# A change to a kernel

A Trainium2 kernel in raw Bass. Each change is traced through the code before it is run; then its result is given, and at the end why.

## The inputs

From the reference program:

~~~python
kernel_name = 'mk_seq_preln_d2_jaxref_r8_3e2ecb'
~~~

The reference program's inputs, by name, type and shape:

~~~text
L0_attn_inputs: float32 [4, 512, 128]
L0_attn_A: float32 [128]
L0_attn_BC: float32 [128, 128]
L0_ffn_wqkv: float32 [2, 128, 1536]
L0_ffn_q_scale: float32 [2, 64]
L0_ffn_k_scale: float32 [2, 64]
L0_ffn_wo: float32 [2, 512, 128]
L0_ffn_ln_g: float32 [2, 128]
L0_ffn_ln_b: float32 [2, 128]
L0_ffn_w1: float32 [2, 128, 682]
L0_ffn_b1: float32 [2, 682]
L0_ffn_w2: float32 [2, 341, 128]
L0_ffn_b2: float32 [2, 128]
L1_attn_Wq: float32 [128, 128]
L1_attn_bq: float32 [128]
L1_attn_Wk: float32 [128, 128]
L1_attn_bk: float32 [128]
L1_attn_Wv: float32 [128, 1024]
L1_attn_bv: float32 [1024]
L1_attn_gamma: float32 [128]
L1_attn_beta: float32 [128]
L1_ffn_gate_w: float32 [128, 32]
L1_ffn_shared_gate_w: float32 [128, 256]
L1_ffn_shared_up_w: float32 [128, 256]
L1_ffn_shared_down_w: float32 [256, 128]
L1_ffn_routed_gate_w: float32 [32, 128, 256]
L1_ffn_routed_up_w: float32 [32, 128, 256]
L1_ffn_routed_down_w: float32 [32, 256, 128]
~~~

## The kernel

This version passes the check below. Parts that the changes do not touch are left out, as marked.

~~~python
import concourse.bass as bass
from concourse import mybir
from contextlib import ExitStack
FP = mybir.dt.float32
BF = mybir.dt.bfloat16
I32 = mybir.dt.int32
U32 = mybir.dt.uint32
ALU = mybir.AluOpType
ACT = mybir.ActivationFunctionType
AX = mybir.AxisListType
P = 128
BATCH, SEQ = 4, 512
TOK = BATCH * SEQ
NT = SEQ // P
TILES = TOK // P
# ... lines 16 to 33 left out
EXP, INTER = 32, 256
IC = INTER // P
SLOT_TILES = TILES + EXP - 1
# ... lines 37 to 53 left out
def build(nc, A, out):
    with ExitStack() as ctx:
# ... lines 56 to 59 left out
        region_a = sb("region_a", [P, EXP * 2 * INTER])
        region_d = sb("region_d", [P, EXP * IC * P + 88])
# ... lines 62 to 74 left out
        ZEROS = 4 * ROW
        zeros = part(region_a, ZEROS)
# ... lines 77 to 90 left out
        xr = sb("xr", [P, TILES, P])
# ... lines 92 to 140 left out
        att = y[1]
        ones_f = sb("ones_f", [P, EXP])
        sel = sb("sel", [P, 2, 2 * (VG + 1)])
        ones_row = hT[1][0:NSH, 320:320 + P // 2].bitcast(BF)
        gate_w = hT[1][:, 384:384 + EXP]
# ... lines 146 to 154 left out
        wgu = region_a[:, :].rearrange("p (e n) -> p e n", e=EXP)
        wd = region_d[:, 0:EXP * IC * P].rearrange("p (e c n) -> p e c n", e=EXP, c=IC)
        rows_m = region_b[:, half_st:half_st + TILES * ROW].rearrange("p (t c) -> p t c", t=TILES)
# ... lines 158 to 161 left out
        consts, tri_f = region_r[:, 768:896 + TILES], region_r[:, 896 + TILES:1024 + TILES]
        tri = region_r[:, 1040:1104].bitcast(BF)
        ones_b = region_r[:, 1104:1168].bitcast(BF)
        slot_id = region_r[:, 1168:1168 + AHEAD].bitcast(U32)
        hot = region_r[:, 1184:1440].bitcast(BF).rearrange("p (t e) -> p t e", t=TILES)
        silu_s = qk_f
        act_s = [region_b[:, at:at + 1024].rearrange("p (c t) -> p c t", c=IC) for at in (5120, 9344)]
        y_g = region_b[:, 0:2048].rearrange("p (t c) -> p t c", t=TILES)
        m1, m2 = region_r[:, 2048:2560], region_r[:, 2560:3072]
        m3 = region_r[0:1, 3072:3072 + (LOOP_TILES + AHEAD) * EXP]
# ... lines 172 to 175 left out
        act_r = [region_r[:, 6400 + i * INTER:6400 + (i + 1) * INTER] for i in range(2)]
        actT = [region_r[:, 6912 + i * INTER:6912 + (i + 1) * INTER] for i in range(2)]
        ys = [region_r[:, 7424 + i * P:7424 + (i + 1) * P] for i in range(AHEAD)]
        warm2 = hT[1][:, 448:449]
        rmax, rev2, esc, score, slot_f = (region_b[:, 8608 + i * TILES:8608 + (i + 1) * TILES] for i in range(5))
        slot_i = region_b[:, 8688:8704].bitcast(U32)
        ntile, incl, base_e = (region_b[:, 8704 + i * EXP:8704 + (i + 1) * EXP] for i in range(3))
        exp_of_f = region_b[0:1, 8800:8800 + LOOP_TILES + AHEAD]
        exp_of = region_b[0:1, 8864:8864 + LOOP_TILES + AHEAD].bitcast(I32)
        xs_dram = nc.dram_tensor("xs_dram", (SLOT_ROWS, ROW), FP).ap()
        y_dram = nc.dram_tensor("y_dram", (AHEAD + TOK, P), FP).ap()
        base_c = region_r[:, 0:NT * 2 * DH].rearrange("p (t z d) -> p t z d", t=NT, z=2)
        base_s = region_r[:, 512:1024].rearrange("p (t z d) -> p t z d", t=NT, z=2)
        scales = region_r[:, 1024:1024 + LAYERS * 4 * DH].rearrange("p (l c z d) -> p l c z d", l=LAYERS, c=2, z=2)
        mask_f = region_r[:, 2048:2048 + 2 * P].rearrange("p (m k) -> p m k", m=2)
        ps = ctx.enter_context(nc.psum_tensor("ps", [P, 8 * BANK], FP))
        def bank(n, width=BANK, of=1):
            return ps[:, n * BANK:n * BANK + width * of]
        S = {n: sem(n) for n in (
            "x_in", "small_in", "warm", "ones_f", "w_in", "tabs", "idn", "zero_p",
            "ln_turn", "norm_turn", "v_turn", "ln_stats", "ln_mv", "ln_eps", "ln_rstd", "ln_out",
            "xnT_mm", "scanned", "bc_mm", "x1", "yT_mm", "hT_lo", "hT_hi",
            "qk_mm", "v_mm", "squared", "ssq", "ssq_c", "length", "root", "newton", "rnormed", "normed", "rot_a", "rot_bb", "rotated",
            "v_sb", "qkT_mm", "qkT_sb", "s_mm", "smax", "diffed", "pT_mm", "exped", "o_mm",
            "o_rec", "o_norm", "oT_mm", "oT_sb", "wo_mm", "y_att", "hs_top", "based_y", "based", "hnT_mm", "hnT_sb",
            "up_mm", "gelued", "acted", "down_mm", "y_out", "stored")}
        v_off_in = [sem(f"v_off_in{s}") for s in range(2)]
        hs_in = [sem(f"hs_in{s}") for s in range(2)]
        T = {n: sem("l1_" + n) for n in (
            "w_in", "wv_in", "wv", "q_bias", "vv", "ones_row", "zero", "ones", "xn_mm", "xn_sb", "qk_mm", "v_mm", "v_sb", "part", "rest", "parts", "stored",
            "d_mm", "mx", "ms_mm", "ms_part", "ms_sb", "f_mm", "ex", "pv", "at_sb", "sel_mm", "rec", "att", "x3")}
        st_in = [sem(f"l1_st_in{i}") for i in range(3)]
        sh_in = [sem(f"l1_sh_in{i}") for i in range(3)]
        M = {n: sem("moe_" + n) for n in (
            "zeros", "zeroed", "w_gu", "w_d", "w_in", "w_gate", "lg_used", "tri", "hT_mm", "hT_sb", "logits", "step", "rmax", "esc", "hot",
            "rank_mm", "slots", "scaled", "up_mm", "silu", "acted", "down_mm", "x4s", "scattered",
            "sp_turn", "pool_turn", "ids", "xT_mm", "xT_sb", "gu_mm", "r_silu", "r_act", "actT_mm", "actT_sb", "y_mm", "y_sb", "x4")}
        xs_in = [sem(f"moe_xs_in{i}") for i in range(AHEAD)]
        gathered = [sem(f"moe_gathered{i}") for i in range(BATCH)]
        ys_out = [sem(f"moe_ys_out{i}") for i in range(AHEAD)]
        block = ctx.enter_context(nc.Block())
        def experts(engine, step):
            for r in range(AHEAD):
                step(0, r, False)
            with engine.Fori(1, PASSES - 1) as i:
                for r in range(AHEAD):
                    step(i, r, False)
            for r in range(AHEAD):
                step(PASSES - 1, r, True)
        def l1_steps():
            n = BATCH * 16
            for what, b in (("stat", 0), ("stat", 1), ("apply", 0), ("pre", 0), ("qk", 0), ("split", 0), ("load", 0),
                            ("apply", 1), ("sums", 0), ("val", 0), ("pre", 1), ("stat", 2), ("qk", 1), ("val", 1),
                            ("split", 1), ("load", 1), ("apply", 2), ("pre", 2)):
                yield what, b, 0
            early = {0: (("stat", 3),), 1: (("qk", 2),), 3: (("val", 2), ("apply", 3)), 4: (("split", 2),),
                     5: (("load", 2),), 8: (("pre", 3),), 10: (("qk", 3),), 12: (("split", 3),)}
            late = {17: (("load", 3), ("val", 3)), 50: (("rstat", 0),), 52: (("rapply", 0), ("rstat", 1)),
                    53: (("rpre", 0),), 54: (("rapply", 1), ("rstat", 2)), 55: (("rpre", 1), ("route", 0)),
                    57: (("rapply", 2), ("route", 1)), 58: (("rpre", 2), ("scale", 0)),
                    60: (("route", 2), ("scale", 1)), 62: (("scale", 2),)}
            for m in range(LEAD):
                yield "max", m // 16, m % 16
                if m == 16:
                    yield "shift", 0, 0
                for what, b in early.get(m, ()):
                    yield what, b, 0
            for g in range(n):
                yield "probs", g // 16, g % 16
                m = g + LEAD
                if m < n:
                    yield "max", m // 16, m % 16
                if m % 16 == 0 and 16 < m <= n:
                    yield "shift", m // 16 - 1, 0
                if g % 16 == 1 and g > 16:
                    yield "end", g // 16 - 1, 0
# ... lines 252 to 259 stand in the diff
            return 2 + 2 * (n % 2) if n >= SHARED_EARLY else l1_bank["s_up", n // IC, n % IC]
        l1_bank, turn = {}, 0
        for what, b, i in l1_steps():
            if what in ("pre", "qk", "val", "max", "shift", "probs", "rpre", "route", "s_up"):
                l1_bank[what, b, i] = 2 * (turn % 3)
                turn += 1
        def unit(l, s):
            return 2 * l + s
        def ut(l, s, t):
            return 4 * unit(l, s) + t
        UT = 2 * NT
        NU, NUT = 2 * LAYERS, UT * LAYERS
        NLN = 2 + 2 * LAYERS
        def ln_ffn(l, s):
            return 2 + 2 * l + s
        def norms(it, n):
            return it * NLN + max(n + BATCH, 0) + 1
        def z_pad(v):
            return v[:, :, :, :].rearrange("p t h g -> p (t h g)")
        def xr_tiles(it, s):
            return xr[:, bass.ds(it * (2 * NT) + s * NT, NT), :]
        @block.sync
        def _(sp):
            sp.dma_start(xr[:, :, :], A["x"].rearrange("(t p) c -> p t c", p=P)).then_inc(S["x_in"], 16)
            loads = [(a_col[:, :], A["a"]), (bc_w[:, :], A["bc"]), (base_c, A["tab_c"]), (base_s, A["tab_s"]),
                     (mask_f, A["mask"]), (ln_gb[:, :, :], A["ln_gb"]), (b1[:, :, :, :], A["b1"])]
            for dst, src in loads:
                sp.dma_start(dst, src).then_inc(S["small_in"], 16)
            sp.dma_start(scales, A["scales"].partition_broadcast(P)).then_inc(S["small_in"], 16)
            sp.dma_start(b2[:, :, :], A["b2"].partition_broadcast(P)).then_inc(S["small_in"], 16)
            for l in range(LAYERS):
                sp.dma_start(wqkv[l], A["wqkv"][l, :, :]).then_inc(S["w_in"], 16)
                sp.dma_start(wo[l], A["wo"][l, :, :].rearrange("(c p) n -> p c n", p=P)).then_inc(S["w_in"], 16)
                sp.dma_start(w1[l], A["w1"][l, :, :, :, :]).then_inc(S["w_in"], 16)
                sp.dma_start(w2[l][0:HW], A["w2"][l, :, :, :].rearrange("c p n -> p c n")).then_inc(S["w_in"], 16)
            for dst, src in ((wq, A["wq"]), (wk, A["wk"]), (gb1[:, :], A["gb1"]), (bqk[:, :], A["bqk"]),
                             (sel[:, :, :], A["sel"])):
                sp.dma_start(dst, src).then_inc(T["w_in"], 16)
            sp.wait_ge(M["zeros"], 1)
            n_z = SLOT_ROWS // P * ROW // ZEROS
            sp.dma_start(xs_dram.rearrange("(p r) c -> p (r c)", p=P).rearrange("p (n z) -> p n z", z=ZEROS),
                         zeros.unsqueeze(1).to_broadcast([P, n_z, ZEROS])).then_inc(M["zeroed"], 16)
# ... lines 302 to 317 left out
            def ones_under(k):
                rows = kst[k][KS:KS + NSH, :, :].rearrange("p h (n t) -> p (h n) t", t=P)
                sp.dma_start(rows, ones_row.unsqueeze(1).to_broadcast([NSH, H1 * NT, P])).then_inc(T["ones"], 16)
# ... lines 321 to 323 left out
            sp.dma_start(gate_w, A["gate"]).then_inc(M["w_gate"], 16)
            sp.wait_ge(M["zeroed"], 16)
            gu_chunks = [("gu", 2 * c) for c in range(EXP // 2)]
            chunks = gu_chunks[:14] + [("down", 8 * c) for c in range(4)] + gu_chunks[14:]
            for what, b, i in l1_steps():
                k, g = b % 3, 16 * b + i
                if what == "probs" and g % 3 == 1 and chunks:
# ... lines 331 to 335 left out
                    if kind == "gu":
                        sp.dma_start(wgu[:, e0:e0 + 2, :], A["wgu"][:, e0:e0 + 2, :]).then_inc(M["w_gu"], 16)
                    else:
                        sp.dma_start(wd[:, e0:e0 + 8, :, :], A["wd"][:, e0:e0 + 8, :, :]).then_inc(M["w_d"], 16)
                if what == "probs" and g == 48:
                    sp.wait_ge(T["f_mm"], 48)
                    for dst, src in ((consts, A["consts"]), (tri_f, A["tri"]), (sg, A["sg"]), (su, A["su"]),
                                     (sd, A["sd"].rearrange("(c p) n -> p c n", p=P))):
                        sp.dma_start(dst, src).then_inc(M["w_in"], 16)
# ... lines 345 to 367 left out
            sp.wait_ge(M["scattered"], 16 * TILES)
# ... lines 369 to 397 left out
        def _(pool):
# ... lines 399 to 401 left out
            g.memset(zeros, 0.0).then_inc(M["zeros"], 1)
# ... lines 403 to 409 left out
            def power(it, n):
                pool.wait_ge(S["ln_mv"], norms(it, n + 1))
                g.tensor_tensor(var_eps[n % 2][:, :], mv[n % 2][:, :, 1], eps[:, 0:NT], ALU.add).then_inc(S["ln_eps"], 1)
# ... lines 413 to 424 left out
            with pool.Fori(0, PAIRS) as it:
                for s in range(2):
                    power(it, s)
                for l in range(LAYERS):
# ... lines 429 to 433 left out
                    def refine(u):
                        n = UT * l + u
                        pool.wait_ge(S["root"], after(it, NUT, n + 1))
                        g.tensor_tensor(newton, root, root, ALU.mult).then_inc(S["newton"], 1)
                        pool.wait_ge(S["newton"], after(it, 3 * NUT, 3 * n + 1))
                        g.tensor_tensor(newton, newton, ssum_c[:, :], ALU.mult).then_inc(S["newton"], 1)
                        pool.wait_ge(S["newton"], after(it, 3 * NUT, 3 * n + 2))
                        pool.sem_inc(S["norm_turn"], 1)
                        g.tensor_scalar(newton, newton, -0.5, 1.5, ALU.mult, ALU.add).then_inc(S["newton"], 1)
                        pool.wait_ge(S["newton"], after(it, 3 * NUT, 3 * n + 3))
                        g.tensor_tensor(rnorm[:, :], newton, root, ALU.mult).then_inc(S["rnormed"], 1)
                    def rotate_half(u, half):
# ... lines 446 to 448 left out
                        tab = tab_s[:, l, t, :, half * 32:half * 32 + 32].unsqueeze(2).to_broadcast([P, 2, HEADS, 32])
                        g.tensor_tensor(dst, src, tab, ALU.mult).then_inc(S["rot_bb"], 1)
# ... lines 451 to 462 left out
                    for s in range(2):
# ... lines 464 to 466 left out
                        bb = b2[:, l, :].unsqueeze(1).to_broadcast([P, NT, P])
                        last = g.tensor_tensor(ybase[:, :, :], y[s][:, :, :], bb, ALU.add)
                        if l == LAYERS - 1:
                            last.then_inc(S["based_y"], 1)
                            pool.wait_ge(S["based_y"], after(it, 2, s + 1))
                            last = g.tensor_tensor(ybase[:, :, :], ybase[:, :, :], xr_tiles(it, s), ALU.add)
                        last.then_inc(S["based"], 1)
            pool.wait_ge(S["y_out"], after(PAIRS, NU, 0))
            for what, b, i in l1_steps():
                if what == "stat":
                    n = b
                    pool.wait_ge(S["ln_mv"], norms(PAIRS, n + 1))
                    g.tensor_tensor(var_eps[n % 2][:, :], mv[n % 2][:, :, 1], eps[:, 0:NT], ALU.add).then_inc(T["vv"], 1)
                    pool.wait_ge(T["vv"], 2 * b + 1)
                    g.tensor_tensor(var_eps[n % 2][:, :], var_eps[n % 2][:, :], eps[:, 0:NT], ALU.mult).then_inc(T["vv"], 1)
                    pool.wait_ge(T["vv"], 2 * b + 2)
                    g.tensor_tensor(var_eps[n % 2][:, :], var_eps[n % 2][:, :], mv[n % 2][:, :, 1], ALU.add).then_inc(S["ln_eps"], 1)
                    pool.wait_ge(S["ln_eps"], norms(PAIRS, n + 1))
                    g.tensor_tensor(rstd[n % 2][:, :], var_eps[n % 2][:, :], neg_half[:, 0:NT], ALU.pow).then_inc(S["ln_rstd"], 1)
                if (what, b) == ("stat", 0):
                    g.memset(ones_row, 1.0).then_inc(T["ones_row"], 1)
                    for k in range(3):
                        if k == 2:
                            pool.wait_ge(M["zeroed"], 16)
# ... lines 491 to 494 left out
                if what == "split":
                    for z in range(2):
                        pool.wait_ge(T["part"], 4 * b + z + 1)
                        g.tensor_tensor(qk_f[z], qk_f[z], part_of(z, 0), ALU.subtract).then_inc(T["rest"], 1)
# ... lines 499 to 501 left out
                if what == "rstat":
# ... lines 503 to 505 left out
            pool.wait_ge(M["zeroed"], 16)
            for t in range(TILES):
# ... lines 508 to 531 left out
        def _(a):
# ... lines 533 to 537 left out
            with a.Fori(0, PAIRS) as it:
                for l in range(LAYERS):
# ... lines 540 to 546 left out
                    def heads_sb(u):
                        s, t, n = u // NT, u % NT, UT * l + u
                        a.wait_ge(S["qkT_mm"], after(it, NUT, n + 1))
                        cols = slice(t * P, (t + 1) * P)
                        kcols = slice(WIN + t * P, WIN + (t + 1) * P)
# ... lines 552 to 603 left out
            a.wait_ge(T["w_in"], 5 * 16)
            a.wait_ge(T["q_bias"], 1)
            for what, b, i in l1_steps():
# ... lines 607 to 622 left out
                if what == "split":
                    for z in range(2):
                        a.wait_ge(T["rest"], 2 * b + z + 1)
# ... lines 626 to 635 left out
                if (what, i) == ("probs", 10) or what == "end":
                    hg = int(what == "end")
# ... lines 638 to 641 left out
                if what == "route":
                    a.wait_ge(M["rmax"], b + 1)
                    act_(esc[:, b * NT:(b + 1) * NT], rmax[:, b * NT:(b + 1) * NT], ACT.Exp, scale=-1.0).then_inc(M["esc"], 1)
                if what == "s_up":
                    silu(IC * b + i)
                if what == "rpre":
                    a.wait_ge(M["hT_mm"], b + 1)
                    act_(hT_m[:, b * SEQ:(b + 1) * SEQ], bank(l1_bank[what, b, i]), ACT.Copy).then_inc(M["hT_sb"], 1)
# ... lines 650 to 677 left out
        def _(v):
# ... lines 679 to 693 left out
            def norm_apply(it, n, src, dst):
                v.wait_ge(S["ln_mv"], norms(it, n + 1))
                v.wait_ge(S["ln_rstd"], norms(it, n + 1))
                for t in range(NT):
                    last = d.tensor_scalar(dst[:, t, :], src[:, t, :], mv[n % 2][:, t, 0:1],
                                           rstd[n % 2][:, t:t + 1],
                                           ALU.subtract, ALU.mult)
# ... lines 701 to 711 left out
            def scan(b):
# ... lines 713 to 715 left out
                d.tensor_tensor_scan(hT_scan[b % 2], a_col[:, 0:1].to_broadcast([P, SEQ]), bank(6 + b % 2), 0.0,
                                     ALU.mult, ALU.add).then_inc(S["scanned"], 1)
            def recurrence_out(b):
                v.wait_ge(S["bc_mm"], after(0, 0, b + 1))
                d.tensor_tensor(x_of(b), x_of(b), bank(2 + b % 2).rearrange("p (t c) -> p t c", t=NT),
                                ALU.add).then_inc(S["x1"], 1)
            def tables():
                for m in range(2):
                    d.tensor_copy(mask_b[:, m, :], mask_f[:, m, :])
                for l in range(LAYERS):
                    for z in range(2):
                        d.tensor_tensor(tab_c[:, l, :, z, :], base_c[:, :, z, :],
                                        scales[:, l, 0, z, :].unsqueeze(1).to_broadcast([P, NT, DH]), ALU.mult)
                        last = d.tensor_tensor(tab_s[:, l, :, z, :], base_s[:, :, z, :],
                                               scales[:, l, 1, z, :].unsqueeze(1).to_broadcast([P, NT, DH]), ALU.mult)
# ... lines 731 to 751 left out
            with v.Fori(0, PAIRS) as it:
# ... lines 753 to 756 left out
                for l in range(LAYERS):
# ... lines 758 to 760 left out
                    def squares_sum(u):
                        v.wait_ge(S["squared"], after(it, NUT, UT * l + u + 1))
                        d.tensor_reduce(ssum[:, :], sq.rearrange("p (h d) -> p h d", d=DH), AX.X, ALU.add)\
                         .then_inc(S["ssq"], 1)
                    def normalise(u):
# ... lines 766 to 770 left out
                        d.tensor_tensor(qn[n % 2].rearrange("p (h d) -> p h d", d=DH), qk.rearrange("p (h d) -> p h d", d=DH),
                                        rnorm[:, :].unsqueeze(2).to_broadcast([P, 2 * HEADS, DH]), ALU.mult)\
# ... lines 773 to 778 left out
                    def scale_cos(u):
# ... lines 780 to 782 left out
                        d.tensor_tensor(rot[u % HEADS_LAG].rearrange("p (z h d) -> p z h d", z=2, h=HEADS),
                                        qn[n % 2].rearrange("p (z h d) -> p z h d", z=2, h=HEADS),
                                        tab_c[:, l, t, :, :].unsqueeze(2).to_broadcast([P, 2, HEADS, DH]), ALU.mult)\
                         .then_inc(S["rot_a"], 1)
                    def rotate(u):
# ... lines 788 to 790 left out
                        d.tensor_tensor(rot[u % HEADS_LAG], rot[u % HEADS_LAG], rotb[n % 2], ALU.add).then_inc(S["rotated"], 1)
                    def scores_out(u):
# ... lines 793 to 798 left out
                        d.tensor_tensor(sdiff[n % 2], sc, smx[n % 2][:, :].unsqueeze(2).to_broadcast([P, HEADS, P]),
                                        ALU.subtract).then_inc(S["diffed"], 1)
                    def o_out(u):
# ... lines 802 to 807 left out
                        d.tensor_tensor(o_sb[s][:, t, :].rearrange("p (b h d) -> p b h d", b=2, h=4), ob[:, :, :, 0:DH],
                                        orec[n % 2][:, :, :].unsqueeze(3).to_broadcast([P, 2, 4, DH]), ALU.mult)\
                         .then_inc(S["o_norm"], 1)
                    def y_att(s):
                        v.wait_ge(S["wo_mm"], after(it, NU, unit(l, s) + 1))
                        d.tensor_tensor(y[s][:, :, :], y[s][:, :, :], bank(2 + s).rearrange("p (t c) -> p t c", t=NT),
                                        ALU.add).then_inc(S["y_att"], 1)
# ... lines 815 to 821 left out
                    def gated_l0(m):
# ... lines 823 to 825 left out
                        d.scalar_tensor_tensor(out=act[m // HC][:, m % HC, :], in0=ps[0:HW, b0 * BANK:(b0 + 1) * BANK],
                                               scalar=b1[:, l, 0, m % HC:m % HC + 1], in1=gel[:, :], op0=ALU.add,
                                               op1=ALU.mult).then_inc(S["acted"], 1)
                    def y_out(s):
# ... lines 830 to 832 left out
                        d.tensor_tensor(dst, ybase[:, :, :], bank(2 + s).rearrange("p (t c) -> p t c", t=NT),
                                        ALU.add).then_inc(S["y_out"], 1)
# ... lines 835 to 850 left out
                            scores_out(0)
                        if u + 2 < UT:
                            inverse(u + 2)
                        rotate(u)
                    scores_out(1)
                    for u in range(UT):
                        if u + 2 < UT:
                            scores_out(u + 2)
                        o_out(u)
                    y_att(0)
                    hs_stats(0)
                    y_att(1)
                    norm_apply(it, ln_ffn(l, 0), hs[0], hs[0])
                    hs_stats(1)
                    norm_apply(it, ln_ffn(l, 1), hs[1], hs[1])
                    for m in range(2 * HC):
                        gated_l0(m)
                    y_out(0)
                    y_out(1)
            steps = [0]
            def link(ins):
                steps[0] += 1
                ins.then_inc(M["step"], 1)
                v.wait_ge(M["step"], steps[0])
            def choose(b, at):
                def te(x):
                    return x.rearrange("p (t e) -> p t e", t=NT)
                tiles = slice(b * NT, (b + 1) * NT)
                n, lg = NT * EXP, te(ps[:, at:at + NT * EXP])
                top = rmax[:, tiles]
                if b == 0:
                    v.wait_ge(M["w_in"], 5 * 16)
                    d.memset(ones_b, 1.0)
                    d.tensor_copy(tri, tri_f).then_inc(M["tri"], 1)
                d.tensor_reduce(top, lg, AX.X, ALU.max).then_inc(M["rmax"], 1)
                v.wait_ge(M["rmax"], b + 1)
                d.tensor_tensor(te(m1[:, 0:n]), lg, top.unsqueeze(2).to_broadcast([P, NT, EXP]), ALU.is_equal)\
                 .then_inc(M["lg_used"], 1)
                v.wait_ge(M["lg_used"], b + 1)
                link(d.tensor_tensor(te(m2[:, 0:n]), te(m1[:, 0:n]),
                                     consts[:, 0:EXP].unsqueeze(1).to_broadcast([P, NT, EXP]), ALU.mult))
                link(d.tensor_reduce(rev2[:, tiles], te(m2[:, 0:n]), AX.X, ALU.max))
                d.tensor_tensor(hot[:, tiles, :], te(m2[:, 0:n]), rev2[:, tiles].unsqueeze(2).to_broadcast([P, NT, EXP]),
                                ALU.is_equal).then_inc(M["hot"], 1)
                v.wait_ge(M["hot"], b + 1)
            def scale_rows(b):
                tiles = slice(b * NT, (b + 1) * NT)
                sc = score[:, tiles]
                v.wait_ge(M["esc"], b + 1)
                link(d.tensor_scalar(sc, esc[:, tiles], 1.0, None, ALU.add))
                link(d.reciprocal(sc, sc))
                v.wait_ge(M["hT_mm"], b + 1)
                d.tensor_copy(rows_m[:, tiles, P:ROW], consts[:, P + b * NT:P + (b + 1) * NT].unsqueeze(2))
                d.tensor_tensor(h_m[:, tiles, :], h_m[:, tiles, :], sc.unsqueeze(2).to_broadcast([P, NT, P]), ALU.mult)\
                 .then_inc(M["scaled"], 1)
            def gate_s(n):
                b, c = n // IC, n % IC
                v.wait_ge(M["silu"], n + 1)
                if b >= 2 and c == 0:
                    v.wait_ge(M["down_mm"], b - 1)
                at = up_banks(n) + 1
                d.tensor_tensor(act_s[b % 2][:, c, :], silu_s[n % 2], bank(at), ALU.mult).then_inc(M["acted"], 1)
            def add_s(b):
                v.wait_ge(M["down_mm"], b + 1)
                xb = xr[:, b * NT:(b + 1) * NT, :]
                d.tensor_tensor(xb, xb, bank(6).rearrange("p (t c) -> p t c", t=NT), ALU.add).then_inc(M["x4s"], 1)
            v.wait_ge(T["w_in"], 5 * 16)
            d.tensor_scalar(bqk[:, 0:1], bqk[:, 0:1], DK ** -0.5, None, ALU.mult).then_inc(T["q_bias"], 1)
            for what, b, i in l1_steps():
                xb = xr[:, b * NT:(b + 1) * NT, :]
                if what == "stat":
                    norm_stats(PAIRS, b, xb)
                if what == "apply":
                    if b:
                        v.wait_ge(T["xn_mm"], b)
                    norm_apply(PAIRS, b, xb, z1)
                if what == "sums":
                    v.wait_ge(T["wv_in"], 32)
                    d.tensor_reduce(wvg, wv_raw.rearrange("p (c j) -> p c j", j=GRP), AX.X, ALU.add)
                    d.tensor_reduce(bvg, bv_raw.rearrange("p (c j) -> p c j", j=GRP), AX.X, ALU.add).then_inc(T["wv"], 1)
                if what == "val":
# ... lines 932 to 935 left out
                    d.tensor_tensor(v1[b % 3][:, :, :, 0:VG], bank(l1_bank[what, b, i]).rearrange("p (t h g) -> p t h g", t=NT, h=H1),
                                    bvg.rearrange("p (h g) -> p h g", h=H1).unsqueeze(1).to_broadcast([P, NT, H1, VG]),
                                    ALU.add).then_inc(T["v_sb"], 1)
# ... lines 939 to 956 left out
                if what == "end":
# ... lines 958 to 962 left out
                    d.tensor_tensor(att[:, :, :].rearrange("p t c -> p (t c)").rearrange("p (b j g) -> p b j g", b=2, j=16),
                                    o[:, :, :, 0:VG], arec[:, :, :].unsqueeze(3).to_broadcast([P, 2, 16, VG]), ALU.mult)\
                     .then_inc(T["att"], 1)
                    v.wait_ge(T["att"], b + 1)
                    xb = xr[:, b * NT:(b + 1) * NT, :]
                    d.tensor_tensor(xb, xb, att[:, :, :], ALU.add).then_inc(T["x3"], 1)
                if what == "rstat":
                    v.wait_ge(T["x3"], b + 1)
                    norm_stats(PAIRS, BATCH + b, xb)
                if what == "rapply":
                    if b == 0:
                        v.wait_ge(T["f_mm"], 32)
                        v.wait_ge(T["xn_mm"], BATCH)
                    norm_apply(PAIRS, BATCH + b, xb, h_m[:, b * NT:(b + 1) * NT, :])
                if what == "s_up":
                    gate_s(IC * b + i)
                if what == "s_down":
                    add_s(b)
                if what == "scale":
                    scale_rows(b)
                if what == "route":
                    v.wait_ge(M["logits"], b + 1)
                    choose(b, l1_bank[what, b, i] * BANK)
            def te(x):
                return x.rearrange("p (t e) -> p t e", t=TILES)
            v.wait_ge(M["rank_mm"], 1)
            cnt = bank(1)[:, 0:EXP]
            link(d.tensor_tensor(m1.rearrange("p (e k) -> p e k", e=EXP), cnt.unsqueeze(2).to_broadcast([P, EXP, TILES]),
                                 consts[:, EXP:EXP + TILES].unsqueeze(1).to_broadcast([P, EXP, TILES]), ALU.is_gt))
            link(d.tensor_reduce(ntile, m1.rearrange("p (e k) -> p e k", e=EXP), AX.X, ALU.add))
# ... lines 993 to 999 stand in the diff
            scale_rows(BATCH - 1)
            for n in range(SHARED_EARLY, SHARED_EARLY + IC):
                gate_s(n)
            add_s(SHARED_EARLY // IC)
            nst = LOOP_TILES + AHEAD
            m3v = m3.rearrange("p (j e) -> p j e", e=EXP)
            link(d.tensor_tensor(m3v, consts[0:1, EXP + TILES:EXP + TILES + nst].unsqueeze(2).to_broadcast([1, nst, EXP]),
                                 incl[0:1, :].unsqueeze(1).to_broadcast([1, nst, EXP]), ALU.is_ge))
            link(d.tensor_reduce(exp_of_f, m3v, AX.X, ALU.add))
            d.tensor_scalar(exp_of, exp_of_f, float(EXP - 1), None, ALU.min).then_inc(M["slots"], 1)
            for b in range(SHARED_EARLY // IC + 1, BATCH):
                for c in range(IC):
                    gate_s(IC * b + c)
                add_s(b)
            def gated(t, j):
                v.wait_ge(M["r_silu"], j + 1)
                if not (isinstance(j, int) and j < 2):
                    v.wait_ge(M["actT_mm"], j - 1)
                d.tensor_tensor(act_r[t % 2], silu_r[t % 2], bank(2 + t % 2)[:, INTER:2 * INTER], ALU.mult)\
                 .then_inc(M["r_act"], 1)
            def dve_step(i, r, last):
                if not last or r + UP < AHEAD:
                    gated(r + UP, i * AHEAD + r + UP)
                v.wait_ge(M["y_mm"], i * AHEAD + r + 1)
                v.wait_ge(M["ids"], i * AHEAD + r + 1)
                d.tensor_copy(ys[r], bank(6 + r % 2)[:, 0:P]).then_inc(M["y_sb"], 1)
            v.sem_inc(M["y_sb"], 2)
            for t in range(UP):
                gated(t, t)
            experts(v, dve_step)
            for b in range(BATCH):
                v.wait_ge(gathered[b], 16)
                xb = xr[:, b * NT:(b + 1) * NT, :]
                d.tensor_tensor(xb, xb, y_g[:, b * NT:(b + 1) * NT, :], ALU.add).then_inc(M["x4"], 1)
        @block.tensor
        def _(pe):
            mm, tr = nc.tensor.matmul, nc.tensor.transpose
# ... lines 1037 to 1044 left out
            def recurrence_mm(b):
# ... lines 1046 to 1048 left out
                for t in range(NT):
                    last = mm(bank(2 + b % 2)[:, t * P:(t + 1) * P], hT_scan[b % 2][:, t * P:(t + 1) * P], bc_w[:, :],
# ... lines 1051 to 1062 left out
            pe.wait_ge(S["w_in"], 8 * 16)
            with pe.Fori(0, PAIRS) as it:
                for l in range(LAYERS):
# ... lines 1066 to 1078 left out
                    def project_qkv(u):
# ... lines 1080 to 1087 left out
                        mm(bank((n % 2) * 2), lhs, wqkv[l][:, 0:INNER], start=True, stop=True)
                        mm(bank((n % 2) * 2 + 1), lhs, wqkv[l][:, INNER:2 * INNER], start=True, stop=True)\
                            .then_inc(S["qk_mm"], 1)
                        pe.wait_ge(S["v_sb"], after(it, NUT, n))
                        mm(bank(4), lhs, wqkv[l][:, 2 * INNER:3 * INNER], start=True, stop=True).then_inc(S["v_mm"], 1)
# ... lines 1093 to 1103 left out
                    def scores(u):
# ... lines 1105 to 1111 left out
                        for b in range(2):
                            bk = (n % 2) * 2 + b
                            mm(bank(bk).rearrange("p (h k) -> p h k", h=4), ident_b[:, :],
                               mask_b[:, 0 if t else 1, :].unsqueeze(1).to_broadcast([P, 4, P]),
                               start=True, stop=True, skip_group_check=True)
                            for w in range(2):
                                for h in range(2):
                                    q0 = t * P + w * WIN
                                    last = mm(ps[w * WIN:(w + 1) * WIN, bk * BANK + h * 256:bk * BANK + (h + 1) * 256],
                                              qT[s][:, 2 * b + h, q0:q0 + WIN], kz[s][:, 2 * b + h, :, q0:q0 + P],
                                              start=False, stop=True, skip_group_check=True)
# ... lines 1123 to 1132 left out
                    def values(u):
# ... lines 1134 to 1140 left out
                        for w in range(2):
                            vals = (v_off if w == 0 else v_al)[s]
                            for h in range(HEADS):
                                c0 = (6 + h // 4) * BANK + (h % 4) * VW
                                last = mm(ps[w * WIN:(w + 1) * WIN, c0:c0 + VW], pts[n % 2][:, h, w * WIN:(w + 1) * WIN],
# ... lines 1146 to 1155 left out
                    def project_o(u):
                        s, t, n = u // NT, u % NT, UT * l + u
                        pe.wait_ge(S["oT_sb"], after(it, NUT, n + 1))
                        for c in range(4):
                            last = mm(bank(2 + s)[:, t * P:(t + 1) * P], oT[n % 2][:, c, :], wo[l][:, c, :],
# ... lines 1161 to 1168 left out
                    def up_l0(m):
# ... lines 1170 to 1175 left out
                        for g in range(2):
                            last = mm(ps[0:HW, (b0 + g) * BANK:(b0 + g + 1) * BANK], w1[l][:, g, c, :], hnT[s],
                                      start=True, stop=True)
                        last.then_inc(S["up_mm"], 1)
                    def down_l0(s):
                        pe.wait_ge(S["acted"], after(it, HC * NU, HC * (unit(l, s) + 1)))
                        for t in range(NT):
                            for c in range(HC):
                                last = mm(bank(2 + s)[:, t * P:(t + 1) * P], act[s][:, c, t * P:(t + 1) * P],
# ... lines 1185 to 1211 left out
                            o_T(u + 2)
                    normed_T(0)
                    for m in range(2 * HC):
                        up_l0(m)
                        if m == HC - 1:
                            normed_T(1)
                    down_l0(0)
                    down_l0(1)
            pe.wait_ge(T["w_in"], 5 * 16)
            ring = [(S["y_out"], after(PAIRS, NU, 0))] * 3
            def pair_of_banks(what, b, i, reader):
                at = l1_bank[what, b, i] // 2
                pe.wait_ge(*ring[at])
                ring[at] = reader
                return 2 * at
            def values1(b, i):
                hg, kt = i // 4, i % 4
                pe.wait_ge(T["ex"], 16 * b + 2 * i + 2)
                if kt == 0:
                    if b:
                        pe.wait_ge(T["att"], b)
                    if i == 0:
                        pe.wait_ge(T["v_sb"], b + 1)
                for h in range(4):
                    last = mm(ps[32 * h:32 * (h + 1), (6 + hg) * BANK:(7 + hg) * BANK],
                              v1[b % 3][:, kt, 4 * hg + h, :], pt[i % 2][:, h, :], start=(kt == 0), stop=(kt == NT - 1),
                              skip_group_check=True)
                last.then_inc(T["pv"], 1)
            def shared_up(n, n0):
                c, b = n % IC, n // IC
# ... lines 1242 to 1247 stand in the diff
                    pe.wait_ge(M["x4s"], b)
                else:
                    pe.wait_ge(T["att"], BATCH)
                for t in range(NT):
                    for c in range(IC):
                        last = mm(bank(6)[:, t * P:(t + 1) * P], act_s[b % 2][:, c, t * P:(t + 1) * P], sd[:, c, :],
                                  start=(c == 0), stop=(c == IC - 1))
                last.then_inc(M["down_mm"], 1)
            for what, b, i in l1_steps():
                k = b % 3
                if what == "s_up":
# ... lines 1259 to 1264 stand in the diff
                    for t in range(NT):
                        last = tr(bank(n0)[:, t * P:(t + 1) * P], z1[:, t, :], ident[:, :])
                    last.then_inc(T["xn_mm"], 1)
                if what == "qk":
                    n0 = pair_of_banks(what, b, i, (T["part"], 4 * b + 2))
                    pe.wait_ge(T["xn_sb"], b + 1)
                    mm(bank(n0), wq, xn1[:, :], start=True, stop=True).then_inc(T["qk_mm"], 1)
                    mm(bank(n0 + 1), wk, xn1[:, :], start=True, stop=True).then_inc(T["qk_mm"], 1)
                if what == "val":
                    n0 = pair_of_banks(what, b, i, (T["v_sb"], b + 1))
                    pe.wait_ge(T["wv"], 1)
                    for t in range(NT):
                        last = mm(bank(n0)[:, t * P:(t + 1) * P], xn1[:, t * P:(t + 1) * P], wvg, start=True, stop=True)
                    last.then_inc(T["v_mm"], 1)
                if what == "max":
                    n0 = pair_of_banks(what, b, i, (T["mx"], 16 * b + i + 1))
                    if i == 0:
                        pe.wait_ge(st_in[k], 16 * 2 * len(RUNS) * (b // 3 + 1))
                    h = i // 2
                    for j in range(2):
                        q0 = ((i % 2) * 2 + j) * P
                        last = mm(bank(n0 + j), qst[k][0:KS, h, q0:q0 + P], kst[k][0:KS, h, :], start=True, stop=True)
                    last.then_inc(T["d_mm"], 1)
                if what == "shift":
                    n0 = pair_of_banks(what, b, i, (T["ms_sb"], b + 1))
                    pe.wait_ge(T["mx"], 16 * (b + 1))
                    tr(ps[0:H1 * NT, n0 * BANK:n0 * BANK + P], mneg[b % 2][:, :], ident[:, :]).then_inc(T["ms_mm"], 1)
                if what == "probs":
                    n0 = pair_of_banks(what, b, i, (T["ex"], 16 * b + i + 1))
                    if i == 0:
# ... lines 1295 to 1297 left out
                    for j in range(2):
                        last = mm(bank(n0 + j), kst[k][0:KS + NSH, h0 + j, kt * P:(kt + 1) * P],
                                  qst[k][0:KS + NSH, h0 + j, :], start=True, stop=True)
                    last.then_inc(T["f_mm"], 1)
                    if i % 2 == 1 and (b or i > 1):
                        values1(*divmod(8 * b + i // 2 - 1, 8))
                if what == "rpre":
                    n0 = pair_of_banks(what, b, i, (M["hT_sb"], b + 1))
                    pe.wait_ge(S["ln_out"], norms(PAIRS, BATCH + b + 1))
                    for t in range(NT):
                        last = tr(bank(n0)[:, t * P:(t + 1) * P], h_m[:, b * NT + t, :], ident[:, :])
                    last.then_inc(M["hT_mm"], 1)
                if what == "route":
                    n0 = pair_of_banks(what, b, i, (M["lg_used"], b + 1))
                    pe.wait_ge(M["w_gate"], 16)
                    pe.wait_ge(M["hT_sb"], b + 1)
                    for t in range(NT):
                        c0 = b * SEQ + t * P
                        last = mm(bank(n0)[:, t * EXP:(t + 1) * EXP], hT_m[:, c0:c0 + P], gate_w, start=True, stop=True)
                    last.then_inc(M["logits"], 1)
                if what == "end":
                    if b == BATCH - 1:
                        values1(b, 7)
                    for hg in range(2):
                        pe.wait_ge(T["at_sb"], 2 * b + hg + 1)
                        cols = at_sb[hg].rearrange("p (r l) -> p r l", l=GRP)
                        for par in range(2):
                            for l in range(GRP):
                                dst = ps[64 * par:64 * par + 64, (6 + hg) * BANK:(6 + hg) * BANK + 16 * (VG + 1)]\
                                    .rearrange("p (j l g) -> p j l g", j=2, l=GRP)[:, :, l, :]
                                last = mm(dst, cols[:, :, l], sel[:, par, :].rearrange("p (j g) -> p j g", j=2),
                                          start=True, stop=True)
                    last.then_inc(T["sel_mm"], 1)
# ... lines 1331 to 1345 stand in the diff
            for b in range(SHARED_EARLY // IC, BATCH):
                for n in range(IC * b, IC * (b + 1)):
                    pe.wait_ge(M["acted"], n - 1)
                    shared_up(n, up_banks(n))
                shared_down(b)
            def tokens_T(t, i):
                pe.wait_ge(xs_in[t % AHEAD], i * 16 + 16 * (t // AHEAD + 1))
                tr(bank(t % 2)[:, 0:P], xs_in_sb[t % AHEAD], ident[:, :]).then_inc(M["xT_mm"], 1)
            def expert_of(t, i):
                return pe.value_load(exp_of[0:1, bass.ds(i * AHEAD + t, 1)], min_val=0, max_val=EXP - 1)
            def gate_up(t, i, e):
                pe.wait_ge(M["xT_sb"], i * AHEAD + t + 1)
                mm(bank(2 + t % 2), xsT[t % 2], wgu[:, bass.ds(e, 1), :].rearrange("p a n -> p (a n)"),
                   start=True, stop=True).then_inc(M["gu_mm"], 1)
            def gated_T(t, i):
                pe.wait_ge(M["r_act"], i * AHEAD + t + 1)
                for c in range(IC):
                    last = tr(bank(4 + t % 2)[:, c * P:(c + 1) * P], act_r[t % 2][:, c * P:(c + 1) * P], ident[:, :])
                last.then_inc(M["actT_mm"], 1)
            def down(t, i, e):
                pe.wait_ge(M["actT_sb"], i * AHEAD + t + 1)
                pe.wait_ge(M["y_sb"], i * AHEAD + t + 1)
                for c in range(IC):
                    last = mm(bank(6 + t % 2)[:, 0:P], actT[t % 2][:, c * P:(c + 1) * P],
                              wd[:, bass.ds(e, 1), c, :].rearrange("p a n -> p (a n)"), start=(c == 0), stop=(c == IC - 1))
                last.then_inc(M["y_mm"], 1)
            held = {}
            def pe_step(i, r, last):
                if r == 0:
                    held.clear()
                if not last or r + UP < AHEAD:
# ... lines 1377 to 1385 left out
            pe.wait_ge(M["w_gu"], 16 * 16)
            pe.wait_ge(M["w_d"], 4 * 16)
# ... lines 1388 to 1412 left out
def routing_constants(np):
    row = np.concatenate([EXP - np.arange(EXP), P * np.arange(TILES), np.arange(P - EXP - TILES)])
    ids = AHEAD + P * np.arange(TILES)[None, :] + np.arange(P)[:, None]
    return np.concatenate([np.broadcast_to(row, (P, P)), ids], 1).astype(np.float32)
def selector(np):
    sel = np.zeros((P, 2, 2, VG + 1), np.float32)
# ... lines 1419 to 1423 left out
def arrays_of(np, i):
# ... lines 1425 to 1444 left out
    return {
# ... lines 1446 to 1460 left out
        "wd": c(np.asarray(i["L1_ffn_routed_down_w"]).reshape(EXP, IC, P, P).transpose(2, 0, 1, 3)),
        "consts": routing_constants(np),
        "tri": c(np.triu(np.ones((P, P), np.float32), 1)),
# ... lines 1464 to 1478 left out
~~~

## The check

Each version is built for the chip and then run in the instruction-level simulator with its race detector on. The run must end, and the outputs must be finite and agree with the reference within bounds. A version can fail by a data race, a semaphore race, a deadlock, NaN or inf, wrong values, a read of memory that it has not written, or a refusal by the build. The simulator fills memory that was never written with NaN and refuses most reads of bytes that still belong to an earlier tile. The race detector takes semaphore waits and drains, with what follows from them, as order. Queue order serves between TensorE's matmuls and transposes, except in the row-tile case below; on another engine it does not order a compute instruction's write after an earlier compute instruction's read, whatever the distance. It also counts as data races, when nothing orders them, two engines on one PSUM bank and 32-partition quadrant, reads included; two matmuls from different row tiles of one tiling mode into one bank and quadrant; and two Pool instructions in which different Q7 cores both read or both write the same 16 partitions, the cores being counted from each operand's start partition. A wait on an engine's compute instruction covers its earlier compute instructions. Most reads of SBUF or PSUM bytes last written under another tensor's name are refused, padding included.

## Change 1, to the kernel above

~~~diff
--- before.py
+++ after.py
@@ -252,8 +252,8 @@
                 for what, b in late.get(g, ()):
                     yield what, b, 0
             last = BATCH - 1
-            for step in (("end", last, 0), ("s_up", 0, 0), ("rstat", last, 0), ("s_up", 0, 1), ("rapply", last, 0), ("rpre", last, 0),
-                         ("route", last, 0), ("s_down", 0, 0)):
+            for step in (("end", last, 0), ("s_up", 0, 0), ("rstat", last, 0), ("rank", 0, 0), ("rapply", last, 0),
+                         ("rpre", last, 0), ("s_up", 0, 1), ("route", last, 0), ("s_down", 0, 0)):
                 yield step
         SHARED_EARLY = IC
         def up_banks(n):
@@ -993,7 +993,7 @@
             link(d.tensor_tensor_scan(incl, ones_f[:, :], ntile, 0.0, ALU.mult, ALU.add))
             link(d.tensor_tensor(base_e, incl, ntile, ALU.subtract))
             link(d.scalar_tensor_tensor(out=te(m1), in0=base_e.unsqueeze(1).to_broadcast([P, TILES, EXP]), scalar=float(P),
-                                        in1=te(bank(0)), op0=ALU.mult, op1=ALU.add))
+                                        in1=te(bank(7)), op0=ALU.mult, op1=ALU.add))
             link(d.tensor_tensor(te(m2), te(m1), hot, ALU.mult))
             link(d.tensor_reduce(slot_f, te(m2), AX.X, ALU.add))
             d.tensor_copy(slot_i, slot_f).then_inc(M["slots"], 1)
@@ -1242,6 +1242,15 @@
                 for z, w in enumerate((sg, su)):
                     last = mm(bank(n0 + z), w[:, c * P:(c + 1) * P], hT_m[:, b * SEQ:(b + 1) * SEQ], start=True, stop=True)
                 last.then_inc(M["up_mm"], 1)
+            def rank(t0, t1):
+                own = bank(7)[:, t0 * EXP:t1 * EXP].rearrange("p (t e) -> p t e", e=EXP)
+                mm(own, tri, hot[:, t0:t1, :], start=(t0 == 0), stop=True, skip_group_check=True)
+                for t in range(t0, t1):
+                    for a, b, new in ((t + 1, t1, False), (t1, TILES, t == 0)):
+                        if a < b:
+                            mm(bank(7)[:, a * EXP:b * EXP].rearrange("p (t e) -> p t e", e=EXP), ones_b,
+                               hot[:, t, :].unsqueeze(1).to_broadcast([P, b - a, EXP]), start=new, stop=True,
+                               skip_group_check=True)
             def shared_down(b):
                 pe.wait_ge(M["acted"], IC * (b + 1))
                 if b:
@@ -1259,6 +1268,11 @@
                     shared_up(IC * b + i, pair_of_banks(what, b, i, (M["acted"], IC * b + i + 1)))
                 if what == "s_down":
                     shared_down(b)
+                if what == "rank":
+                    pe.wait_ge(T["att"], BATCH)
+                    pe.wait_ge(M["tri"], 1)
+                    pe.wait_ge(M["hot"], BATCH - 1)
+                    rank(0, TILES - NT)
                 if what == "pre":
                     n0 = pair_of_banks(what, b, i, (T["xn_sb"], b + 1))
                     pe.wait_ge(S["ln_out"], norms(PAIRS, b + 1))
@@ -1331,15 +1345,8 @@
             pe.wait_ge(T["x3"], BATCH)
             pe.wait_ge(M["w_in"], 5 * 16)
             pe.wait_ge(T["ex"], 16 * BATCH)
-            pe.wait_ge(M["tri"], 1)
             pe.wait_ge(M["hot"], BATCH)
-            hot_all = hot.rearrange("p t e -> p (t e)")
-            mm(bank(0), tri, hot_all, start=True, stop=True, skip_group_check=True)
-            for t in range(TILES - 1):
-                rest = TILES - 1 - t
-                mm(bank(0)[:, (t + 1) * EXP:].rearrange("p (t e) -> p t e", e=EXP), ones_b,
-                   hot[:, t, :].unsqueeze(1).to_broadcast([P, rest, EXP]), start=False, stop=True,
-                   skip_group_check=True)
+            rank(TILES - NT, TILES)
             for t in range(TILES):
                 last = mm(bank(1)[:, 0:EXP], ones_b, hot[:, t, :], start=(t == 0), stop=(t == TILES - 1))
             last.then_inc(M["rank_mm"], 1)
~~~

### Trace

1. Hunks in order.
   - Step list: `("rank", 0, 0)` is added after `rstat`, and `("s_up", 0, 1)` moves after `rpre`.
   - DVE `scalar_tensor_tensor`: `in1` goes from bank 0 to bank 7.
   - PE: new helper `rank(t0, t1)`, bank 7, operands `tri`, `ones_b`, `hot`.
   - PE loop: `rank` branch with waits `att` >= 4, `tri` >= 1, `hot` >= 3, then `rank(0, 12)`.
   - After the loop: the old bank 0 block and its `tri` wait go, and `rank(12, 16)` comes in. The `cnt` matmuls in bank 1 stay.

2. Ring of bank pairs. `turn` advances for pre, qk, val (4 each), max and probs (64 each), shift (4), and rpre and route (3 each before the tail). That makes 150 before the tail, so `s_up` 0 gets 150 % 3 = 0.
   - Before: s_up0 bank 0, s_up1 bank 2, rpre3 bank 4, route3 bank 0.
   - After: s_up0 bank 0, rpre3 bank 2, s_up1 bank 4, route3 bank 0.
   - `pair_of_banks` waits for the previous reader of the pair. For route3 that is `acted` >= 1. `rank` is not in the tuple that takes a bank, so it does not disturb the count.

3. Do the later fixed banks still match? `up_banks(n)` for n = 2 gives bank 2, with wait `acted` >= 1. Bank 2 now last held rpre3, whose reader is `hT_sb` 4, and route3 on PE already waited `pe.wait_ge(M["hT_sb"], b + 1)` with b = 3. For n = 3, banks 4 and 5 held s_up1, and the wait is `acted` >= 2, exactly its reader. The new order fits.

4. Could the moved `s_up` deadlock? PE runs s_up0, rank, rpre3, s_up1, route3. DVE runs end3, gate 0, rstat3, rapply3, gate 1, route3. ACT's rpre copy waits on `hT_mm` 4, which PE issues before s_up1. Its `silu(1)` follows the copy, and gate 1 follows `silu(1)`. rank needs `hot` 3, produced by route 2 at g = 60, `att` 4, produced in end3, and `tri` 1, produced in `choose(0)` before any `hot`. No cycle appears in the printed lines.

5. Removed waits: `M["tri"] >= 1` now stands earlier in the rank branch, on the same engine. `choose(0)` issues `d.memset(ones_b, 1.0)` before `d.tensor_copy(tri, tri_f).then_inc(M["tri"], 1)`, and a wait covers earlier DVE instructions, so `ones_b` is ready too. Hot columns for tiles 0..11 are covered by `hot` >= 3, and tiles 12..15 by the `hot` >= 4 wait before the second call.

6. Is bank 7 free at rank? Its last users are `values1`, the ACT copies to `at_sb`, and the selector matmuls, read by DVE into `att`. The count `att` 4 follows all of them. `s_down` uses bank 6. Later `down` writes bank 7 for odd t; its wait is `y_sb`, seeded by `v.sem_inc(M["y_sb"], 2)` after many `link` waits on DVE, the first of which follows the bank 7 read. Bank ownership is closed. The moved DVE operand is one PSUM input beside an SBUF one, which is legal.

7. Shapes: `own` for (0, 12) is 384 columns and `hot[:, 0:12, :]` is 12 x 32. For t = 0 the pieces are tiles 1..11 (352 columns) and tiles 12..15 (128 columns). At t = 11 the first range is empty and the guard `a < b` skips it. In the second call `(16, 16)` is always skipped. All fit one bank.

8. Do the start flags keep the sum? Run `rank(0, 12)`:
   - `own`: start=True clears bank 7's written-bits, writes columns 0..383, and sets their bits.
   - t = 0, tiles 1..11, start=False: adds to columns 32..383.
   - t = 0, tiles 12..15: `new` is `t == 0`, so start=True. The Trainium skill, on PSUM, says such a matmul clears the bits of the whole 2 KiB bank in the quadrants it writes, not merely its own columns. It writes 128 partitions, so all four quadrants. Columns 384..511 are set; columns 0..383 keep data with clear bits.
   - t = 1, tiles 2..11, start=False: the bits of columns 64..383 are clear, so it overwrites. The `tri` part and tile 0's counts are lost there.
   - t = 2 onward: columns from 96 up have bits set, so it adds.
   - t = 10, a late trip: tile 11 receives its last addition, but its total is only hot[1..10].

9. Does the second call mend it? `rank(12, 16)` has start=False and touches only columns 384..511, where bits are set. Those columns are right. Tiles 0 and 1 also hold right data. Tiles 2..11 stay wrong.

10. Effect. For tiles 2..11 the rank no longer counts earlier rows of the same tile. All tokens of one tile that chose one expert get one slot: 128 tokens over 32 experts must collide. `slot_i` comes from these values through `m1 * hot` and the reduction. The scatter puts several rows into one row of `xs_dram`, and one survives. At least 96 tokens per damaged tile are lost.

11. What does the output then hold? Each slot row carries its token id in the column from `consts` (`AHEAD + token`). Of the token rows of `y_dram`, one per token, only those of surviving ids can be written. The printed initial fill covers `xs_dram` only ("zeros", "zeroed"); no semaphore names a fill of `y_dram`. The lost tokens' rows stay unwritten, so NaN, and the gather into `y_g` reads them. The scatter and gather lines are left out, so whether the simulator first reports colliding scatters or an unwritten read cannot be seen.

12. Weighing: banks, waits and ring close. The start flag on the second range at t = 0 is a certain fault on every schedule, as PE order fixes it. The forecast is duplicate slots, lost tokens, and NaN from rows of `y_dram` never written. Plain wrong values is the next likeliest form, if those rows are filled in unseen lines.

Verdict before the run: it produces NaN or inf (chance of passing: 5 in 100).

### Result

The version failed with a data race.

~~~text
RaceCondition: Single-core race (core 0)
WRITE(xs_dram) without proper synchronization with prior op WRITE(xs_dram) that updates moe_scattered to 32, but this WRITE only waited on moe_scattered >= 0. Both are SDMA packets (numbered per (queue, engine) ring, over the whole run, in the order their producers registered them): prior is packet #1 on SWDGE queue 0 (qPoolDynamic) engine 15; current is packet #2 on SWDGE queue 0 (qPoolDynamic) engine 2: different SDMA engines of one queue, and nothing but a waited semaphore orders packets across engines. Remedy: wait the earlier DMA's semaphore before issuing the later one, or keep every pac [cut]
Prior Instruction I-1012 :  PL DMACopy out=[dt.float32@xs_dram_set:[[129, 6656], [1, 129]]] in=[dt.float32@region_b_set+2177:[[10400, 128], [1, 129]], dt.uint32@region_b_set+8689:[[10400, 128], [1, 1]], R[Pool_last_index_1010]] queue=qPoolDynamic mode=Copy oob_is_err=True cce_op=AluOpType.bypass single_packet=False ant_dge_precooked=False  update:S[moe_scattered]+=16
Current Instruction I-1015 :  PL DMACopy out=[dt.float32@xs_dram_set:[[129, 6656], [1, 129]]] in=[dt.float32@region_b_set+2306:[[10400, 128], [1, 129]], dt.uint32@region_b_set+8690:[[10400, 128], [1, 1]], R[Pool_last_index_1013]] queue=qPoolDynamic mode=Copy oob_is_err=True cce_op=AluOpType.bypass single_packet=False ant_dge_precooked=False  update:S[moe_scattered]+=16
~~~

## Trying a fix

Step 8 found it. In the message, I-1012 takes offsets at `region_b` column 8689, tile 1, and I-1015 at 8690, tile 2, the first damaged one. Their rows of `xs_dram` meet without a wait. The second range must never pass start=True.

~~~diff
--- before.py
+++ after.py
@@ -1247,8 +1247,8 @@
                 mm(own, tri, hot[:, t0:t1, :], start=(t0 == 0), stop=True, skip_group_check=True)
                 for t in range(t0, t1):
-                    for a, b, new in ((t + 1, t1, False), (t1, TILES, t == 0)):
+                    for a, b in ((t + 1, t1), (t1, TILES)):
                         if a < b:
                             mm(bank(7)[:, a * EXP:b * EXP].rearrange("p (t e) -> p t e", e=EXP), ones_b,
-                               hot[:, t, :].unsqueeze(1).to_broadcast([P, b - a, EXP]), start=new, stop=True,
+                               hot[:, t, :].unsqueeze(1).to_broadcast([P, b - a, EXP]), start=False, stop=True,
                                skip_group_check=True)
             def shared_down(b):
~~~

The first `own` matmul clears the bits of all of bank 7, so the first write to columns 384..511 overwrites old data and later ones add. Columns 0..383 keep their bits, and every slot becomes unique again. The patch adds no wait and no space. What remains is a fault hidden behind the race, in the moved `s_up` or in bank 7's use by left-out lines; the printed waits make that unlikely. Chance of passing: 91 in 100.

The patched version passed the check.

The run confirms the cure in the simulator; the patched version was not run on a chip. With no second start, the split count leaves distinct slots, so the race is removed at its source. No wait is added, and the early `rank(0, 12)` and the moved `s_up` stay, so nothing is given up. Changing only `t == 0` to `False` in the tuple would mend it as well. No run tested the moved `s_up` alone.

## Why change 1 failed

The deciding rule is the Trainium skill's on PSUM: a matmul with the start flag clears the written-bits of the whole 2 KiB bank in the quadrants it writes. Before the change, the single start stood on the first matmul into the bank, which covered all 16 tiles, and every later one added.

The race is between tiles, not within one. Tile 1 stays right: its slots are base + count0 + in-tile rank. Tile 2 is left with hot[1]'s count, so every row choosing expert e gets base + count1. With count0 above zero, that is a tile 1 slot whenever count0 <= count1. Correct slots are disjoint, so those scatters needed no order between them.

A chip would be harmed: the PSUM page says partial sums are overwritten without an error, and of the rows sharing a slot only one is kept.

The trace in hindsight. Steps 8 and 9 reached the cause. Step 12 ranked its consequences wrongly: "The forecast is duplicate slots, lost tokens, and NaN from rows of `y_dram` never written". It assumed that the damage first shows at the gather.

Step 10 had already put several rows into one row of `xs_dram`, but looked only inside a tile. It never compared slots across tiles, where two separate DMAs overlap before any read of `y_dram`. The printed `sp.wait_ge(M["scattered"], 16 * TILES)` shows one shared count for all scatters, and the check fails a version for a data race, taking semaphore waits and drains as order. Whether each scatter waits for the last stands in omitted lines; the message then shows that I-1015 had waited only on `moe_scattered >= 0`. Before the run, that possibility already deserved a higher rank than an unseen lack of a fill.

Step 11 left the order between the two reports open, and step 12 then chose NaN only because no fill of `y_dram` is printed. No run showed NaN from `y_dram`. Step 6 is wrong that the first `link` wait follows the bank 7 read: several come before it, and the one that orders the read is the `link` around that `scalar_tensor_tensor` itself, which still precedes `v.sem_inc(M["y_sb"], 2)`. The ring count of 150 in step 2 holds, and the patched version passed with the step order of steps 3 and 4 unchanged.

To carry over. When an accumulation in one PSUM bank is split into column ranges, put the start flag on the first matmul into that bank and quadrant, and allow no other start there while any range still has to be added to. When the damaged values are scatter indices, compare them between successive scatters, since a collision there is a DRAM race where no wait orders the scatters, and it can be reported before any wrong or NaN output.
